# A change to a kernel

A Trainium2 kernel in raw Bass. Each change is traced through the code before it is run; then its result is given, and at the end why.

## The inputs

From the reference program:

~~~python
kernel_name = 'mk_seq_preln_d2_jaxref_r8_2521b6'
~~~

The reference program's inputs, by name, type and shape:

~~~text
L0_attn_x: float32 [2, 1024, 128]
L0_attn_w_qkv: float32 [384, 128]
L0_attn_w_proj: float32 [128, 128]
L0_attn_b_proj: float32 [128]
L0_attn_w_dwc: float32 [128, 3]
L0_attn_b_dwc: float32 [128]
L0_ffn_router_w: float32 [8, 128]
L0_ffn_w1: float32 [8, 128, 512]
L0_ffn_w2: float32 [8, 512, 128]
L1_attn_Wa: float32 [128, 128]
L1_attn_Wx: float32 [128, 128]
L1_attn_ba: float32 [128]
L1_attn_bx: float32 [128]
L1_attn_Lam: float32 [128]
L1_ffn_router_scale: float32 [128]
L1_ffn_router_w: float32 [128, 8]
L1_ffn_gating_w: float32 [8, 2, 256, 128]
L1_ffn_linear_w: float32 [8, 256, 128]
L1_ffn_per_expert_scale: float32 [8]
~~~

## The kernel

This version passes the check below. Parts that the changes do not touch are left out, as marked.

~~~python
import concourse.bass as bass
from concourse import mybir
from contextlib import ExitStack
BATCH, SEQ, CH = 2, 1024, 128
TOKENS = BATCH * SEQ
P = 128
TILES = TOKENS // P
TG = 4
GROUPS = TILES // TG
GT = TG * P
BT = TILES // BATCH
BG = GROUPS // BATCH
# ... lines 13 to 17 left out
EXPERTS, TOP = 8, 2
HID0, HID1 = 512, 256
SLOT_TILES = TOKENS * TOP // P + EXPERTS - 1
PEEL, STEPS = 3, 6
ROUNDS = (SLOT_TILES - PEEL - 1) // STEPS
# ... lines 23 to 25 left out
DUMP_TILES = SLOT_TILES - TOKENS * TOP // P + 1
# ... lines 27 to 29 left out
CHUNK = 1024
WCOLS = EXPERTS * (HID0 + HID0 + 2 * HID1 + HID1)
CHUNKS = WCOLS // CHUNK
LOW_POOL = 5
CHUNKS0 = EXPERTS * 2 * HID0 // CHUNK
# ... lines 35 to 37 left out
def two_layers(nc, x, wqkv, wproj, cols, rows, wpack, wa, wx, out, upto=99):
# ... lines 39 to 46 left out
    with ctx:
# ... lines 48 to 53 left out
        XNT = sb("XNT", [P, GROUPS, GT])
        BQ = sb("BQ", [P, 2, GROUPS, GT])
# ... lines 56 to 77 left out
        PAD = sb("PAD", [P, XW])
        IOTA8 = sb("IOTA8", [P, EXPERTS])
        EBASE = sb("EBASE", [P, EXPERTS])
        JIDX = sb("JIDX", [P, SLOT_TILES])
# ... lines 82 to 110 left out
        TE = sb("TE", [P, 2, SLOT_TILES * EXPERTS])
        TR = sb("TR", [P, 3, SLOT_TILES])
        TBL = sb("TBL", [P, 2, 2, SLOT_TILES], i32)
# ... lines 114 to 116 left out
        META = sb("META", [P, 2, SLOT_TILES, 2])
# ... lines 118 to 133 left out
        def part(c, low):
            at = (c if c < CHUNKS0 else c - CHUNKS0) * CHUNK
            if at < UP_COLS:
                at += low * UP_COLS
                return W[:, at:at + CHUNK]
            pairs = W[:, 2 * at:2 * (at + CHUNK)].rearrange("p (n two c) -> p n two c", two=2, c=CH)
            return pairs[:, :, low, :]
        def chunk(c):
            at = (c if c < CHUNKS0 else c - CHUNKS0) * CHUNK
# ... lines 143 to 145 left out
        names = """x0 x1 x2 x3 wqkv wproj small wawx const dest wraw0 wraw1 whi wlo dumped out
# ... lines 147 to 151 left out
        for n in """stats aggr ve rstd norm xs0 xs1 xs2 xt xh xl h1 gel h ht hh hl y ys yo0 yo1 yo2
# ... lines 153 to 161 left out
        def tile(c, i):
            return c if i is None else i * STEPS + c
        def column(c, i):
            return slice(c, c + 1) if i is None else bass.ds(i * STEPS + c, 1)
        def dma_count(c, i):
            return 16 * (c // 3 + 1) if i is None else (i * (STEPS // 3) + (c // 3 + 1)) * 16
        def pipeline(engine, step):
            for c in range(PEEL):
                step(c, None)
            with engine.Fori(0, ROUNDS) as i:
                for c in range(PEEL, PEEL + STEPS):
                    step(c, i)
            for c in range(LAST, SLOT_TILES):
                step(c, None)
        def sp_ffn(sp, l):
            B, RB = l * SLOT_TILES, l * 16 * (SLOT_TILES // 3)
            sp.wait_ge(s[f"padrow_{l}"], 1)
            for e in range(EXPERTS):
                r = sp.value_load(CNTI[0:1, l, 0, e:e + 1], min_val=e * REG, max_val=e * REG + TOKENS)
                sp.dma_start(slots_d[l][bass.ds(r, P), :], PAD[:, :]).then_inc(s[f"pads_{l}"], 16)
            sp.wait_ge(s[f"table_{l}"], 1)
            sp.wait_ge(s[f"scat_{l}"], 16 * TILES * TOP)
            sp.wait_ge(s[f"pads_{l}"], 16 * EXPERTS)
            def load(c, i):
                row = sp.value_load(TBL[0:1, l, 0, column(c, i)], min_val=0, max_val=XROWS - P)
                if c >= 3:
                    sp.wait_ge(s["meta"], tile(c, i) + (B - 2))
                sp.dma_start(XS[c % 3][:, :], slots_d[l][bass.ds(row, P), :]).then_inc(s[f"xs{c % 3}"], 16)
            pipeline(sp, load)
            for u in range(3):
                sp.wait_ge(s[f"yo{u}"], RB + 16 * (SLOT_TILES // 3))
            for g in range(GROUPS):
                for k in range(TOP):
                    r0 = k * TOKENS + g * GT
                    sp.dma_start(BQ[:, k, g].rearrange("p (t c) -> p t c", t=TG),
                                 ys_d[l][r0:r0 + GT, :].rearrange("(t p) c -> p t c", p=P)
                                 ).then_inc(s[f"yl{g}_{l}"], 16)
        @block.sync
        def _(sp):
            for g in range(GROUPS):
                sp.dma_start(X[:, g * TG:(g + 1) * TG, :], x_v[:, g * TG:(g + 1) * TG, :]
                             ).then_inc(s[f"x{g}"], 16)
                if g == 0:
                    sp.dma_start(WQKV[:, :], wqkv).then_inc(s["wqkv"], 16)
            def weights(first, end):
                for c in range(first, end):
                    if c >= 2:
                        sp.wait_ge(s["whi"], c - 1)
# ... lines 210 to 221 stand in the diff
            if upto >= 4:
                weights(CHUNKS0 + 2, CHUNKS)
            if upto >= 5:
                sp_ffn(sp, 1)
            if upto < 4:
                sp.wait_ge(s["wawx"], 32)
            done = {1: "x1a", 2: "x1a", 3: "res_0", 4: "xc"}.get(upto, "res_1")
            for g in range(GROUPS):
                sp.wait_ge(s[done], g + 1)
                sp.dma_start(out_v[:, g * TG:(g + 1) * TG, :], X[:, g * TG:(g + 1) * TG, :]
                             ).then_inc(s["out"], 16)
            sp.wait_ge(s["out"], 16 * GROUPS)
        def pool_rstd(pool, l, g):
            sl = slice(g * TG, (g + 1) * TG)
            pool.wait_ge(s["ve"], l * GROUPS + g + 1)
            nc.gpsimd.tensor_tensor(RSTD[:, l, sl], VE[:, l, sl], NEGHALF[:, :], ALU.pow
                                    ).then_inc(s["rstd"], 1)
        def pool_rms(pool, b):
            sl = slice(b * BT, (b + 1) * BT)
            pool.wait_ge(s["mse_1"], b + 1)
            nc.gpsimd.tensor_tensor(RSTD[:, 4, sl], VE[:, 4, sl],
                                    NEGHALF[:, 0:1].to_broadcast([P, BT]), ALU.pow).then_inc(s["rms_1"], 1)
        def pool_scatter(pool, l, b, tiles):
            pool.wait_ge(s[f"slot_{l}"], b + 1)
            pool.wait_ge(s[f"row_{l}"], b + 1)
            pool.wait_ge(s[f"copy_{l}"], b + 1)
            for t in range(b * BT + tiles.start, b * BT + tiles.stop):
                for k in range(TOP):
                    nc.gpsimd.indirect_dma_start(
                        slots_d[l][:, :], bass.IndirectOffsetOnAxis(SL[:, l, t, k:k + 1], 0),
                        PB[:, k, t, :], None, bounds_check=XROWS - 1, oob_is_err=False
                    ).then_inc(s[f"scat_{l}"], 16)
        def pool_ffn(pool, l):
            B, RB = l * SLOT_TILES, l * 16 * (SLOT_TILES // 3)
            def send(c, i):
                if c >= 3:
                    pool.wait_ge(s[f"yo{c % 3}"], dma_count(c - 3, i) + RB)
                pool.sem_inc(s["ysfree"], 1)
                pool.wait_ge(s["yrow"], tile(c, i) + (B + 1))
                pool.sem_inc(s["sent"], 1)
                nc.gpsimd.indirect_dma_start(
                    ys_d[l][:, :], bass.IndirectOffsetOnAxis(YROW[c % 3][:, :], 0),
                    YS[c % 3][:, :], None, bounds_check=TOP * TOKENS - 1, oob_is_err=False
                ).then_inc(s[f"yo{c % 3}"], 16)
            pipeline(pool, send)
        def pool_sum(pool, l, g):
            pool.wait_ge(s[f"yl{g}_{l}"], 16 * TOP)
            nc.gpsimd.tensor_tensor(Q[:, g], Q[:, g], K[:, g], ALU.add).then_inc(s[f"sum_{l}"], 1)
        @block.gpsimd
        def _(pool):
            g_ = nc.gpsimd
            c = [0]
            def const(ins, wait=True):
                c[0] += 1
                ins.then_inc(s["const"], 1)
                if wait:
                    pool.wait_ge(s["const"], c[0])
            const(g_.memset(NEGHALF[:, :], -0.5), False)
            const(g_.memset(ONES[:, :], 1.0), False)
            const(g_.memset(IDENT[:, :], 0.0), False)
            const(g_.memset(NLOWER[:, :], -1.0), False)
            const(g_.memset(RESET[:, :, :], 1.0), False)
            const(g_.memset(HEADM[:, :], 1.0), False)
            const(g_.memset(PAD[:, :], 0.0))
            const(g_.affine_select(out=IDENT[:, :], in_=IDENT[:, :], compare_op=ALU.not_equal, fill=1.0,
                                   base=0, pattern=[[-1, P]], channel_multiplier=1), False)
            const(g_.affine_select(out=NLOWER[:, :], in_=NLOWER[:, :], compare_op=ALU.is_ge, fill=0.0,
                                   base=0, pattern=[[-1, P]], channel_multiplier=1), False)
            const(g_.memset(RESET[:, :, 0:1], 0.0), False)
            hm = HEADM[:, :].rearrange("p (h d) -> p h d", d=HD)
            const(g_.affine_select(out=hm, in_=hm, compare_op=ALU.is_ge, fill=0.0,
                                   base=0, pattern=[[-HD, HEADS], [0, HD]], channel_multiplier=1))
            const(g_.affine_select(out=hm, in_=hm, compare_op=ALU.is_ge, fill=0.0,
                                   base=HD - 1, pattern=[[HD, HEADS], [0, HD]], channel_multiplier=-1), False)
            const(g_.memset(PAD[:, CH:CH + 1], float(NO_ROW)), False)
            for b in range(BATCH):
                const(g_.memset(O[:, b, 0:1], 0.0), False)
                const(g_.memset(O[:, b, SEQ + 1:SEQ + 2], 0.0), False)
            const(g_.memset(EPSC[:, :], FOCUS_EPS), False)
            const(g_.iota(IOTA8[:, :], pattern=[[1, EXPERTS]], base=0, channel_multiplier=0,
                          allow_small_or_imprecise_dtypes=True), False)
            const(g_.iota(EBASE[:, :], pattern=[[REG, EXPERTS]], base=0, channel_multiplier=0,
                          allow_small_or_imprecise_dtypes=True), False)
            const(g_.iota(JIDX[:, :], pattern=[[1, SLOT_TILES]], base=0, channel_multiplier=0,
                          allow_small_or_imprecise_dtypes=True))
            assert c[0] == NC_TOTAL, c[0]
            for g in range(GROUPS):
                pool_rstd(pool, 0, g)
            wl = [0]
            def low(n, end=LOW_POOL):
                for _ in range(n):
                    k = wl[0]
                    if k >= end:
                        return
                    wl[0] += 1
                    pool.wait_ge(s["whi"], k + 1)
                    g_.tensor_tensor(part(k, 1), chunk(k), part(k, 0).bitcast(f32), ALU.subtract
                                     ).then_inc(s["wlo"], 1)
            pool.wait_ge(s["bias"], 1)
            for g in range(GROUPS):
                pool.wait_ge(s["norm"], TG * (g + 1))
                g_.tensor_tensor(X[:, g * TG:(g + 1) * TG, :], X[:, g * TG:(g + 1) * TG, :],
                                 BIAS[:, 0:CH].unsqueeze(1).to_broadcast([P, TG, CH]), ALU.add
                                 ).then_inc(s["xb"], 1)
                low(1)
            if upto < 2:
                low(CHUNKS0)
            if upto >= 2:
                pool_rstd(pool, 1, 0)
                pool_rstd(pool, 1, 1)
                pool.wait_ge(s["o"], GROUPS)
                g_.iota(PB[:, :, :, CH:CH + 1].rearrange("p k t a -> p k (t a)"),
                        pattern=[[TOKENS, TOP], [P, TILES]], base=0, channel_multiplier=1,
                        allow_small_or_imprecise_dtypes=True).then_inc(s["dest"], 1)
                low(1)
                pool.wait_ge(s["dest"], 1)
                pool_scatter(pool, 0, 0, range(0, 2))
                pool_rstd(pool, 1, 2)
                pool_rstd(pool, 1, 3)
                pool_scatter(pool, 0, 0, range(2, BT))
                pool_scatter(pool, 0, 1, range(BT))
            if upto >= 3:
                pool_ffn(pool, 0)
                if upto == 3:
                    for g in range(GROUPS):
                        pool_sum(pool, 0, g)
            if upto >= 4:
                for b in range(BATCH):
                    for g in range(b * BG, (b + 1) * BG):
# ... lines 351 to 363 stand in the diff
                pool_scatter(pool, 1, 0, range(2, 3))
                pool_rms(pool, 1)
                pool_scatter(pool, 1, 0, range(3, BT))
                pool_scatter(pool, 1, 1, range(BT))
                pool_ffn(pool, 1)
                for g in range(GROUPS):
                    pool_sum(pool, 1, g)
        def act_copy(act, dst, src, sm):
            nc.scalar.activation(dst, src, ACT.Copy).then_inc(s[sm], 1)
        def act_turned(act, l, g):
            act.wait_ge(s[f"nT_ps_{l}"], g + 1)
            act_copy(act, XNT[:, g], turn_bank[l][g][:, :], f"nT_{l}")
        def act_second(act, l, b):
            sl = slice(b * BT, (b + 1) * BT)
            act.wait_ge(s["norm"], (2 * l + 1) * TILES + BT * (b + 1))
            act_copy(act, PB[:, 1, sl, 0:CH], PB[:, 0, sl, 0:CH], f"copy_{l}")
        def act_exps(act, l, b):
            sl = slice(b * BT, (b + 1) * BT)
            act.wait_ge(s[f"exps_{l}"], b + 1)
            nc.scalar.activation(EX[:, l, sl], EX[:, l, sl], ACT.Exp).then_inc(s[f"ex_{l}"], 1)
        def act_ffn(act, l):
            B, RB = l * SLOT_TILES, l * 16 * (SLOT_TILES // 3)
            F = HID0 if l == 0 else HID1
            def first(c, i):
                act.wait_ge(s["xt"], tile(c, i) + (B + 1))
                act_copy(act, XH[c % 3][:, :], bank[0][:, 0:P], "xh")
            def gelu(c, i):
                act.wait_ge(s["h1"], tile(c, i) + (B + 1))
                if l == 0:
                    nc.scalar.activation(H[c % 3][:, :], bank[1 + c % 3][:, :], ACT.Gelu).then_inc(s["gel"], 1)
                else:
                    nc.scalar.activation(G0[c % 3][:, :], bank[1 + c % 3][:, 0:F], ACT.Gelu_apprx_tanh
                                         ).then_inc(s["gel"], 1)
            def high(c, i):
                act.wait_ge(s["ht"], tile(c, i) + (B + 1))
                act_copy(act, HH[c % 3][:, 0:F], bank[4 + c % 2][:, 0:F], "hh")
            def weigh_low(c, i):
                act.wait_ge(s["y"], tile(c, i) + (B + 1))
                act.wait_ge(s["ysfree"], tile(c, i) + (B + 1))
                nc.scalar.activation(YS[c % 3][:, :], bank[6 + c % 2][:, CH:2 * CH], ACT.Copy,
                                     scale=META[:, l, column(c, i), 1]).then_inc(s["ylo"], 1)
            def step(c, i):
                if c + 1 < SLOT_TILES:
                    first(c + 1, i)
                if c >= 3:
                    weigh_low(c - 3, i)
                gelu(c, i)
                if c >= 1:
                    high(c - 1, i)
            first(0, None)
            pipeline(act, step)
            weigh_low(SLOT_TILES - 3, None)
            high(SLOT_TILES - 1, None)
            weigh_low(SLOT_TILES - 2, None)
            weigh_low(SLOT_TILES - 1, None)
        @block.scalar
        def _(act):
# ... lines 421 to 427 left out
            def high(n, end=CHUNKS0):
                for _ in range(n):
                    k = wh[0]
                    if k >= end:
                        return
                    wh[0] += 1
                    act.wait_ge(s[f"wraw{k % 2}"], 16 * (k // 2 + 1))
                    act_copy(act, part(k, 0), chunk(k), "whi")
            act.wait_ge(s["bias_ps"], 1)
            act_copy(act, BIAS[:, :], bank[7][:, 0:CH + EXPERTS], "bias")
            def turned(g):
                act.wait_ge(s["xnT_ps"], g + 1)
                act_copy(act, XNT[:, g], bank[g % 2][:, :], "xnT")
            def squares(g):
                act.wait_ge(s["k"], g + 1)
                a_.activation(K[:, g], bank[2][:, :], ACT.Relu).then_inc(s["rk"], 1)
                act.wait_ge(s["rk"], g + 1)
                if g >= 2:
                    act.wait_ge(s["k3"], g - 1)
                a_.activation(SQ[:, 1, g % 2], K[:, g], ACT.Square, bias=EPSC[:, :]).then_inc(s["k2"], 1)
                act.wait_ge(s["q"], g + 1)
                a_.activation(Q[:, g], bank[4][:, :], ACT.Relu).then_inc(s["rq"], 1)
                act.wait_ge(s["rq"], g + 1)
                if g >= 2:
                    act.wait_ge(s["q3"], g - 1)
                a_.activation(SQ[:, 0, g % 2], Q[:, g], ACT.Square, bias=EPSC[:, :]).then_inc(s["q2"], 1)
            def attention_out(g):
                act.wait_ge(s["oT_ps"], g + 1)
                act_copy(act, O[:, g // 2, 1 + (g % 2) * GT:1 + (g % 2 + 1) * GT], v_bank[g][:, :],
                         "o")
            turned(0)
            for g in range(GROUPS):
                if g + 1 < GROUPS:
                    turned(g + 1)
                squares(g)
                if g < 2:
                    high(1)
            high(1)
            attention_out(0)
            attention_out(1)
            high(1)
            attention_out(2)
            high(1)
            attention_out(3)
            if upto < 2:
                high(CHUNKS0)
            if upto >= 2:
                act_turned(act, 0, 0)
# ... lines 476 to 481 stand in the diff
                act_exps(act, 0, 1)
                high(CHUNKS0)
                a_.activation(WARM[:, 0:1], EPSC[:, :], ACT.Gelu)
            if upto >= 3:
                act_ffn(act, 0)
            if upto >= 4:
                act.wait_ge(s["y"], SLOT_TILES)
# ... lines 489 to 497 stand in the diff
                                  bias=COLS[:, C_BA:C_BA + 1]).then_inc(s["r"], 1)
                    act.wait_ge(s["i_ps"], g + 1)
                    a_.activation(K[:, g], bank[4 + g % 2][:, :], ACT.Sigmoid,
                                  bias=COLS[:, C_BX:C_BX + 1]).then_inc(s["i"], 1)
                def decay(groups):
# ... lines 503 to 526 stand in the diff
                act_exps(act, 1, 1)
                high(CHUNKS, CHUNKS)
                a_.activation(WARM[:, 1:2], EPSC[:, :], ACT.Gelu_apprx_tanh)
                act_ffn(act, 1)
        def transposes(pe, dst, src, g, ln, sm_out):
            for t in range(TG):
                if ln is not None:
                    pe.wait_ge(s["norm"], ln * TILES + g * TG + t + 1)
                last = nc.tensor.transpose(dst[:, t * P:(t + 1) * P], src(t), IDENT[:, :])
            last.then_inc(s[sm_out], 1)
        def pe_turn(pe, l, g):
            if l == 1 and g >= 2:
                pe.wait_ge(s["nT_1"], g - 1)
            transposes(pe, turn_bank[l][g], lambda t: PB[:, 0, g * TG + t, 0:CH], g, 2 * l + 1, f"nT_ps_{l}")
        def pe_logits(pe, l, b):
            if l == 1:
                pe.wait_ge(s["rsc"], 1)
            rw = COLS[:, C_R0:C_R0 + EXPERTS] if l == 0 else RSC[:, :]
            for g in range(b * BG, (b + 1) * BG):
                pe.wait_ge(s[f"nT_{l}"], g + 1)
                for t in range(TG):
                    at = ((g % BG) * TG + t) * EXPERTS
                    last = nc.tensor.matmul(logit_bank[l][b][:, at:at + EXPERTS], XNT[:, g, t * P:(t + 1) * P],
                                            rw, start=True, stop=True)
            last.then_inc(s[f"logit_ps_{l}"], 1)
        def pe_rank(pe, l, b):
            pe.wait_ge(s[f"sel_{l}"], b + 1)
            o = rank_bank[l][b][:, 0:BT * EXPERTS].rearrange("p (t e) -> p t e", e=EXPERTS)
            nc.tensor.matmul(o, NLOWER[:, :], M[:, l, b].rearrange("p e t -> p t e"), start=True, stop=False)
            last = nc.tensor.matmul(o, ONES[:, :], MC[:, l, b].rearrange("p e t -> p t e"), start=False, stop=(b == 0))
            if b == 1:
                before = MC[:, l, 0, :, BT - 1]
                nc.tensor.matmul(o, ONES[:, :], before.unsqueeze(1).to_broadcast([P, BT, EXPERTS]),
                                 start=False, stop=True)
                n = rank_bank[l][b][:, BT * EXPERTS:(BT + 1) * EXPERTS]
                nc.tensor.matmul(n, ONES[:, :], before, start=True, stop=False)
                last = nc.tensor.matmul(n, ONES[:, :], MC[:, l, 1, :, BT - 1], start=False, stop=True)
            last.then_inc(s[f"rank_ps_{l}"], 1)
        def pe_ffn(pe, l):
            B, RB = l * SLOT_TILES, l * 16 * (SLOT_TILES // 3)
            F = HID0 if l == 0 else HID1
            up_h, up_l = (W[:, i * UP_COLS:(i + 1) * UP_COLS].rearrange("p (e n) -> p e n", e=EXPERTS)
                          for i in range(2))
            dn = W[:, 2 * UP_COLS:2 * UP_COLS + 2 * EXPERTS * F].rearrange("p (e k n) -> p e k n", e=EXPERTS, n=2 * CH)
            held = [pe.alloc_register(f"expert{u}_{l}") for u in range(3)]
            def fetch(c, i):
                pe.reg_load(held[c % 3], TBL[0:1, l, 1, column(c, i)])
            def expert(c):
# ... lines 575 to 596 left out
            def down(c, i):
                e = expert(c)
                pe.wait_ge(s["hl"], tile(c, i) + (B + 1))
                if c >= 2:
                    pe.wait_ge(s["ys"], tile(c, i) + (B - 1))
# ... lines 602 to 611 left out
            def step(c, i):
                if c + 1 < SLOT_TILES:
                    xpose(c + 1, i)
                else:
                    pe.wait_ge(s["xl"], B + SLOT_TILES)
# ... lines 617 to 621 left out
                if c + 1 < SLOT_TILES:
# ... lines 623 to 627 left out
            hxpose(SLOT_TILES - 1, None)
            down(SLOT_TILES - 2, None)
            down(SLOT_TILES - 1, None)
        @block.tensor
        def _(pe):
            mm = nc.tensor.matmul
            pe.wait_ge(s["const"], NC_TOTAL)
# ... lines 635 to 674 left out
            def attend(g):
                pe.wait_ge(s["kvb"], 2 * (g // 2 + 1))
                pe.wait_ge(s["q3"], g + 1)
                pe.wait_ge(s["rk"], GROUPS)
                pe.wait_ge(s["rq"], GROUPS)
                pe.wait_ge(s["xnT"], GROUPS)
# ... lines 681 to 687 left out
            def turn_out(g):
                pe.wait_ge(s["ot"], g + 1)
                pe.wait_ge(s["vr"], GROUPS - 1 + g % 2)
# ... lines 691 to 693 left out
            def output(g):
                pe.wait_ge(s["o"], 2 * (g // 2) + 2)
                pe.wait_ge(s["wk"], 3)
                pe.wait_ge(s["xnT"], GROUPS)
                if g >= 2:
                    pe.wait_ge(s["x1a"], g - 1)
                    if upto >= 2:
                        pe.wait_ge(s["nT_0"], g - 1)
                b, first = g // 2, (g % 2) * GT
                for t in range(TG):
                    for k in range(3):
                        at = first + t * P + k
                        last = mm(bank[g % 2][:, t * P:(t + 1) * P], O[:, b, at:at + P], WK[:, k, :],
                                  start=(k == 0), stop=(k == 2))
                last.then_inc(s["proj"], 1)
            turn(0)
            turn(1)
            project(0)
            turn(2)
            project(1)
            kv_sum(0)
            turn(3)
            project(2)
            kv_sum(1)
            project(3)
            attend(0)
            attend(1)
            kv_sum(2)
            turn_out(0)
            turn_out(1)
            kv_sum(3)
            output(0)
            output(1)
            attend(2)
            attend(3)
            turn_out(2)
            turn_out(3)
            if upto >= 2:
                pe_turn(pe, 0, 0)
                pe_turn(pe, 0, 1)
                pe_logits(pe, 0, 0)
            output(2)
            if upto >= 2:
                pe_rank(pe, 0, 0)
            output(3)
            if upto >= 2:
                pe_turn(pe, 0, 2)
                pe_turn(pe, 0, 3)
                pe_logits(pe, 0, 1)
                pe_rank(pe, 0, 1)
            if upto >= 3:
# ... lines 745 to 762 stand in the diff
                        pe.wait_ge(s["xc"], g - 1)
# ... lines 764 to 779 stand in the diff
                pe_rank(pe, 1, 1)
                pe_ffn(pe, 1)
        def ln_stats(v, l, g, src):
            for t in range(g * TG, (g + 1) * TG):
                nc.vector.bn_stats(ST[:, l, t], src(t)).then_inc(s["stats"], 1)
            for t in range(g * TG, (g + 1) * TG):
                v.wait_ge(s["stats"], l * TILES + t + 1)
                nc.vector.bn_aggr(MV[:, l, t], ST[:, l, t]).then_inc(s["aggr"], 1)
            v.wait_ge(s["aggr"], l * TILES + TG * (g + 1))
            sl = slice(g * TG, (g + 1) * TG)
            nc.vector.tensor_scalar_add(VE[:, l, sl], MV[:, l, sl, 1], LN_EPS).then_inc(s["ve"], 1)
        def ln_norm(v, l, g, src, dst):
            v.wait_ge(s["rstd"], l * GROUPS + g + 1)
            for t in range(g * TG, (g + 1) * TG):
                nc.vector.tensor_scalar(dst(t), src(t), MV[:, l, t, 0:1], RSTD[:, l, t:t + 1],
                                        ALU.subtract, ALU.mult).then_inc(s["norm"], 1)
        def dve_mse(v, b):
            sl = slice(b * BT, (b + 1) * BT)
            v.wait_ge(s["rstd"], 3 * GROUPS + BG * (b + 1))
            ve = VE[:, 4, sl]
            nc.vector.tensor_tensor(ve, MV[:, 3, sl, 1], RSTD[:, 3, sl], ALU.mult).then_inc(s["msq"], 1)
            v.wait_ge(s["msq"], 2 * b + 1)
            nc.vector.tensor_tensor(ve, ve, RSTD[:, 3, sl], ALU.mult).then_inc(s["msq"], 1)
            v.wait_ge(s["msq"], 2 * b + 2)
            nc.vector.tensor_scalar_add(ve, ve, RMS_EPS).then_inc(s["mse_1"], 1)
        def dve_route(v, l, b, chain):
            V = nc.vector
            sl = slice(b * BT, (b + 1) * BT)
            def link(ins):
                chain[0] += 1
                ins.then_inc(s[f"chain_{l}"], 1)
                v.wait_ge(s[f"chain_{l}"], chain[0])
            def plain(ins):
                chain[0] += 1
                ins.then_inc(s[f"chain_{l}"], 1)
            logit = logit_bank[l][b][:, 0:BT * EXPERTS].rearrange("p (t e) -> p t e", e=EXPERTS)
            v.wait_ge(s[f"logit_ps_{l}"], b + 1)
            V.tensor_copy(LG[:, l, sl], logit).then_inc(s[f"lg_{l}"], 1)
            v.wait_ge(s[f"lg_{l}"], b + 1)
            for t in range(b * BT, (b + 1) * BT):
                plain(V.max(V8[:, l, t], LG[:, l, t]))
            v.wait_ge(s[f"chain_{l}"], chain[0])
            for t in range(b * BT, (b + 1) * BT):
                plain(V.max_index(I8[:, l, t], V8[:, l, t], LG[:, l, t]))
            v.wait_ge(s[f"chain_{l}"], chain[0])
            link(V.tensor_copy(IF[:, l, sl], I8[:, l, sl, 0:TOP]))
            full = [P, BT, TOP, EXPERTS]
            link(V.tensor_tensor(OH[:, l, sl], IOTA8[:, :].unsqueeze(1).unsqueeze(1).to_broadcast(full),
# ... lines 828 to 890 left out
        def dve_table(v, l, chain):
# ... lines 892 to 903 left out
            full = [P, SLOT_TILES, EXPERTS]
# ... lines 905 to 915 left out
        def dve_ffn(v, l):
            B, RB = l * SLOT_TILES, l * 16 * (SLOT_TILES // 3)
# ... lines 918 to 925 left out
            def weigh(c, i):
                v.wait_ge(s["ylo"], tile(c, i) + (B + 1))
                V.scalar_tensor_tensor(YS[c % 3][:, :], bank[6 + c % 2][:, 0:CH], META[:, l, column(c, i), 1],
                                       YS[c % 3][:, :], ALU.mult, ALU.add).then_inc(s["ys"], 1)
# ... lines 930 to 938 left out
            def step(c, i):
                if c + 1 < SLOT_TILES:
# ... lines 941 to 949 left out
            weigh(SLOT_TILES - 3, None)
            hlow(SLOT_TILES - 1, None)
            weigh(SLOT_TILES - 2, None)
            weigh(SLOT_TILES - 1, None)
# ... lines 954 to 959 left out
        def _(v):
# ... lines 961 to 963 left out
            v.wait_ge(s["const"], NC_TOTAL)
# ... lines 965 to 1018 left out
            norm(1)
            v.wait_ge(s["wproj"], 16)
            V.tensor_scalar_mul(WK[:, 0], WP[:, :], COLS[:, 0:1]).then_inc(s["wk"], 1)
            V.tensor_scalar_mul(WK[:, 2], WP[:, :], COLS[:, 2:3]).then_inc(s["wk"], 1)
            V.scalar_tensor_tensor(WK[:, 1], WP[:, :], COLS[:, 1:2], WP[:, :], ALU.mult, ALU.add
                                   ).then_inc(s["wk"], 1)
            norm(2)
            features(0)
            stats(3)
            norm(3)
            features(1)
            features(2)
            kv_block(0)
            attended(0)
            attended(1)
            features(3)
            kv_block(1)
            projected(0)
            projected(1)
            pbrow = lambda t: PB[:, 0, t, 0:CH]
            def stats_in(l, g, done, n):
                v.wait_ge(s[done], n)
                ln_stats(v, l, g, xrow)
            def low(first, end):
                for k in range(first, end):
                    v.wait_ge(s["whi"], k + 1)
                    v.wait_ge(s["wlo"], k)
                    V.tensor_tensor(part(k, 1), chunk(k), part(k, 0).bitcast(f32), ALU.subtract
                                    ).then_inc(s["wlo"], 1)
            if upto < 2:
                attended(2)
                attended(3)
                projected(2)
                projected(3)
            if upto >= 2:
                chain = [0]
                stats_in(1, 0, "x1a", 1)
                stats_in(1, 1, "x1a", 2)
                attended(2)
                attended(3)
                ln_norm(v, 1, 0, xrow, pbrow)
                ln_norm(v, 1, 1, xrow, pbrow)
                dve_route(v, 0, 0, chain)
                dve_weights(v, 0, 0, chain)
                dve_slots(v, 0, 0, chain)
                projected(2)
                projected(3)
                stats_in(1, 2, "x1a", 3)
# ... lines 1067 to 1077 stand in the diff
                    for g in range(GROUPS):
                        dve_residual(v, 0, g)
            if upto >= 4:
                v.wait_ge(s["y"], SLOT_TILES)
                low(CHUNKS0, CHUNKS0 + 2)
                def norm3(g):
                    ln_norm(v, 2, g, xrow, lambda t: XN[:, t, :])
                for b in range(BATCH):
                    for g in range(b * BG, (b + 1) * BG):
                        dve_residual(v, 0, g)
                        stats_in(2, g, "res_0", g + 1)
                    for g in range(b * BG, (b + 1) * BG):
                        norm3(g)
                def carried(g):
                    v.wait_ge(s["alam"], 1)
                    v.wait_ge(s["e"], g + 1)
                    V.tensor_scalar_mul(Q[:, g], Q[:, g], ALAM[:, :]).then_inc(s["at"], 1)
                    v.wait_ge(s["at"], g + 1)
                    at = Q[:, g].rearrange("p (t c) -> p t c", t=TG)
                    V.tensor_tensor(XN[:, g * TG:(g + 1) * TG], at, at, ALU.mult).then_inc(s["t2"], 1)
                def recurrence(g):
                    v.wait_ge(s["sq"], g + 1)
                    v.wait_ge(s["ix"], g + 1)
                    V.tensor_tensor(K[:, g], K[:, g], XN[:, g * TG:(g + 1) * TG].rearrange("p t c -> p (t c)"),
                                    ALU.mult).then_inc(s["bt"], 1)
                    v.wait_ge(s["bt"], g + 1)
                    v.wait_ge(s["at"], g + 1)
                    if g:
                        v.wait_ge(s["yscan"], g)
                    b, first = g // 2, 1 + (g % 2) * GT
                    V.tensor_tensor_scan(O[:, b, first:first + GT], Q[:, g], K[:, g],
                                         0.0 if g % 2 == 0 else O[:, b, first - 1:first],
                                         ALU.mult, ALU.add).then_inc(s["yscan"], 1)
                def added(g):
                    v.wait_ge(s["yT"], g + 1)
                    V.tensor_tensor(X[:, g * TG:(g + 1) * TG, :],
                                    bank[6 + g % 2][:, :].rearrange("p (t c) -> p t c", t=TG),
                                    X[:, g * TG:(g + 1) * TG, :], ALU.add).then_inc(s["xc"], 1)
                carried(0)
                carried(1)
                recurrence(0)
                recurrence(1)
            if upto == 4:
                carried(2)
                carried(3)
                for g in (2, 3):
                    recurrence(g)
                for g in range(GROUPS):
                    added(g)
                low(CHUNKS0 + 2, CHUNKS)
            if upto >= 5:
                chain = [0]
                added(0)
                stats_in(3, 0, "xc", 1)
                added(1)
                stats_in(3, 1, "xc", 2)
                ln_norm(v, 3, 0, xrow, pbrow)
                ln_norm(v, 3, 1, xrow, pbrow)
# ... lines 1136 to 1146 stand in the diff
                stats_in(3, 3, "xc", 4)
                ln_norm(v, 3, 2, xrow, pbrow)
                ln_norm(v, 3, 3, xrow, pbrow)
                dve_mse(v, 1)
                dve_route(v, 1, 1, chain)
                dve_weights(v, 1, 1, chain)
                dve_slots(v, 1, 1, chain)
                dve_table(v, 1, chain)
                low(CHUNKS0 + 2, CHUNKS)
                dve_ffn(v, 1)
                for g in range(GROUPS):
                    dve_residual(v, 1, g)
NC_TOTAL = 21
_INS = ["x", "wqkv", "wproj", "cols", "rows", "wpack", "wa", "wx"]
def layout(i):
    import numpy as np
    c = np.ascontiguousarray
    cols = np.concatenate([
        i["L0_attn_w_dwc"], i["L0_attn_b_dwc"][:, None], i["L1_attn_ba"][:, None], i["L1_attn_bx"][:, None],
        i["L1_attn_Lam"][:, None], i["L1_ffn_router_scale"][:, None], i["L0_ffn_router_w"].T,
        i["L1_ffn_router_w"]], axis=1)
    rows = np.concatenate([i["L0_attn_b_proj"], i["L1_ffn_per_expert_scale"]])[None, :]
    w1 = i["L0_ffn_w1"].transpose(1, 0, 2).reshape(P, -1)
    w2 = i["L0_ffn_w2"].reshape(EXPERTS, HID0 // P, P, CH).transpose(2, 0, 1, 3).reshape(P, -1)
    gate = i["L1_ffn_gating_w"].transpose(3, 0, 1, 2).reshape(P, -1)
    lin = i["L1_ffn_linear_w"].reshape(EXPERTS, HID1 // P, P, CH).transpose(2, 0, 1, 3).reshape(P, -1)
    return {"x": c(i["L0_attn_x"]), "wqkv": c(i["L0_attn_w_qkv"].T), "wproj": c(i["L0_attn_w_proj"].T),
            "cols": c(cols), "rows": c(rows), "wpack": c(np.concatenate([w1, w2, gate, lin], axis=1)),
            "wa": c(i["L1_attn_Wa"]), "wx": c(i["L1_attn_Wx"])}
def kernel(**inputs):
    import numpy as _np
    import concourse.bacc as _bacc
    from concourse import mybir as _mybir
    from concourse.bass_utils import run_bass_kernel_spmd as _run
    nc = _bacc.Bacc("TRN2", target_bir_lowering=False, num_devices=1)
    laid = layout({k: _np.asarray(v) for k, v in inputs.items()})
    args = [nc.dram_tensor(f"in_{n}", laid[n].shape, _mybir.dt.from_np(laid[n].dtype), kind="ExternalInput").ap()
            for n in _INS]
    out = nc.dram_tensor("out_0", (BATCH, SEQ, CH), _mybir.dt.float32, kind="ExternalOutput").ap()
    two_layers(nc, *args, out, upto=UPTO)
    r = _run(nc, [{f"in_{n}": laid[n] for n in _INS}], core_ids=[0])
    return r.results[0]["out_0"]
UPTO = 5
~~~

## The check

Each version is built for the chip and then run in the instruction-level simulator with its race detector on. The run must end, and the outputs must be finite and agree with the reference within bounds. A version can fail by a data race, a semaphore race, a deadlock, NaN or inf, wrong values, a read of memory that it has not written, or a refusal by the build. The simulator fills memory that was never written with NaN and refuses most reads of bytes that still belong to an earlier tile. The race detector takes semaphore waits and drains, with what follows from them, as order. Queue order serves between TensorE's matmuls and transposes, except in the row-tile case below; on another engine it does not order a compute instruction's write after an earlier compute instruction's read, whatever the distance. It also counts as data races, when nothing orders them, two engines on one PSUM bank and 32-partition quadrant, reads included; two matmuls from different row tiles of one tiling mode into one bank and quadrant; and two Pool instructions in which different Q7 cores both read or both write the same 16 partitions, the cores being counted from each operand's start partition. A wait on an engine's compute instruction covers its earlier compute instructions. Most reads of SBUF or PSUM bytes last written under another tensor's name are refused, padding included.

## Change 1, to the kernel above

~~~diff
--- before.py
+++ after.py
@@ -210,12 +210,13 @@
                         sp.wait_ge(s["wlo"], c - 1)
                     sp.dma_start(RAW[:, c % 2, :], wpack[:, c * CHUNK:(c + 1) * CHUNK]
                                  ).then_inc(s[f"wraw{c % 2}"], 16)
-            weights(0, CHUNKS0 + 2 if upto >= 4 else CHUNKS0)
-            sp.wait_ge(s["const"], 11)
+            weights(0, 2)
+            sp.wait_ge(s["const"], NC_TOTAL)
             for l in range(2):
                 for d in range(DUMP_TILES):
                     sp.dma_start(slots_d[l][DUMP + d * P:DUMP + (d + 1) * P, :], PAD[:, :]
                                  ).then_inc(s["dumped"], 16)
+            weights(2, CHUNKS0 + 2 if upto >= 4 else CHUNKS0)
             sp.wait_ge(s["dumped"], 16 * 2 * DUMP_TILES)
             if upto >= 3:
                 sp_ffn(sp, 0)
@@ -351,13 +352,20 @@
                         pool_sum(pool, 0, g)
                     for g in range(b * BG, (b + 1) * BG):
                         pool_rstd(pool, 2, g)
-                for g in range(GROUPS):
+                def gated_in(g):
                     pool.wait_ge(s["i"], g + 1)
                     g_.tensor_tensor(K[:, g], K[:, g], XNT[:, g], ALU.mult).then_inc(s["ix"], 1)
+                gated_in(0)
+                gated_in(1)
+            if upto == 4:
+                gated_in(2)
+                gated_in(3)
             if upto >= 5:
                 pool_rstd(pool, 3, 0)
                 pool_rstd(pool, 3, 1)
                 pool_rms(pool, 0)
+                gated_in(2)
+                gated_in(3)
                 pool_scatter(pool, 1, 0, range(0, 2))
                 pool_rstd(pool, 3, 2)
                 pool_rstd(pool, 3, 3)
@@ -476,6 +484,7 @@
                 act_turned(act, 0, 1)
                 act_second(act, 0, 0)
                 act_exps(act, 0, 0)
+                high(2)
                 act_turned(act, 0, 2)
                 act_turned(act, 0, 3)
                 act_second(act, 0, 1)
@@ -489,9 +498,10 @@
                 high(2, CHUNKS)
                 act.wait_ge(s["small"], 32)
                 a_.activation(ALAM[:, :], COLS[:, C_LAM:C_LAM + 1], ACT.Sigmoid).then_inc(s["alam"], 1)
-                def gates(g):
+                def turned_in(g):
                     act.wait_ge(s["t3_ps"], g + 1)
                     act_copy(act, XNT[:, g], bank[g % 2][:, :], "t3")
+                def gates(g):
                     act.wait_ge(s["res_0"], g + 1)
                     act.wait_ge(s["r_ps"], g + 1)
                     a_.activation(Q[:, g], bank[2 + g % 2][:, :], ACT.Sigmoid,
@@ -503,24 +513,32 @@
                     for g in groups:
                         act.wait_ge(s["r"], g + 1)
                         a_.activation(Q[:, g], Q[:, g], ACT.Exp, scale=-float(np.log(8.0))).then_inc(s["e"], 1)
+                def scale_in(groups):
                     for g in groups:
                         act.wait_ge(s["t2"], g + 1)
                         a_.activation(XN[:, g * TG:(g + 1) * TG], XN[:, g * TG:(g + 1) * TG],
                                       ACT.Sqrt, scale=-1.0, bias=ONES[:, 0:1]).then_inc(s["sq"], 1)
+                turned_in(0)
+                turned_in(1)
                 gates(0)
                 gates(1)
                 decay((0, 1))
+                scale_in((0, 1))
+                turned_in(2)
+                turned_in(3)
                 gates(2)
                 gates(3)
                 decay((2, 3))
-                high(2, CHUNKS)
             if upto == 4:
+                scale_in((2, 3))
                 high(CHUNKS, CHUNKS)
             if upto >= 5:
                 act_turned(act, 1, 0)
                 act_turned(act, 1, 1)
                 act_second(act, 1, 0)
                 act_exps(act, 1, 0)
+                scale_in((2, 3))
+                high(2, CHUNKS)
                 act_turned(act, 1, 2)
                 act_turned(act, 1, 3)
                 act_second(act, 1, 1)
@@ -745,18 +763,16 @@
                 pe_ffn(pe, 0)
             if upto >= 4:
                 pe.wait_ge(s["wawx"], 32)
-                for g in range(GROUPS):
+                def turned_in(g):
                     if g >= 2:
                         pe.wait_ge(s["t3"], g - 1)
                     transposes(pe, bank[g % 2], lambda t: XN[:, g * TG + t, :], g, 2, "t3_ps")
+                def gate_products(g):
                     pe.wait_ge(s["t3"], g + 1)
                     if g >= 2:
                         pe.wait_ge(s["i"], g - 1)
                     mm(bank[2 + g % 2][:, :], WA[:, :], XNT[:, g], start=True, stop=True).then_inc(s["r_ps"], 1)
                     mm(bank[4 + g % 2][:, :], WX[:, :], XNT[:, g], start=True, stop=True).then_inc(s["i_ps"], 1)
-                pe.wait_ge(s["ys"], SLOT_TILES)
-                pe.wait_ge(s["r"], GROUPS)
-                pe.wait_ge(s["i"], GROUPS)
                 def scanned(g):
                     pe.wait_ge(s["yscan"], g + 1)
                     if g >= 2:
@@ -764,16 +780,27 @@
                     b, first = g // 2, 1 + (g % 2) * GT
                     transposes(pe, bank[6 + g % 2], lambda t: O[:, b, first + t * P:first + (t + 1) * P], g,
                                None, "yT")
+                turned_in(0)
+                turned_in(1)
+                gate_products(0)
+                gate_products(1)
+                turned_in(2)
+                turned_in(3)
+                pe.wait_ge(s["ys"], SLOT_TILES)
                 scanned(0)
                 scanned(1)
+                gate_products(2)
+                gate_products(3)
+                pe.wait_ge(s["r"], GROUPS)
+                pe.wait_ge(s["i"], GROUPS)
                 if upto >= 5:
                     pe_turn(pe, 1, 0)
                     pe_turn(pe, 1, 1)
                     pe_logits(pe, 1, 0)
+                    pe_rank(pe, 1, 0)
                 scanned(2)
                 scanned(3)
             if upto >= 5:
-                pe_rank(pe, 1, 0)
                 pe_turn(pe, 1, 2)
                 pe_turn(pe, 1, 3)
                 pe_logits(pe, 1, 1)
@@ -1067,11 +1094,12 @@
                 stats_in(1, 3, "x1a", 4)
                 ln_norm(v, 1, 2, xrow, pbrow)
                 ln_norm(v, 1, 3, xrow, pbrow)
+                low(LOW_POOL, LOW_POOL + 2)
                 dve_route(v, 0, 1, chain)
                 dve_weights(v, 0, 1, chain)
                 dve_slots(v, 0, 1, chain)
                 dve_table(v, 0, chain)
-                low(LOW_POOL, CHUNKS0)
+                low(LOW_POOL + 2, CHUNKS0)
             if upto >= 3:
                 dve_ffn(v, 0)
                 if upto == 3:
@@ -1136,11 +1164,11 @@
                 dve_mse(v, 0)
                 carried(2)
                 carried(3)
-                recurrence(2)
-                recurrence(3)
                 dve_route(v, 1, 0, chain)
                 dve_weights(v, 1, 0, chain)
                 dve_slots(v, 1, 0, chain)
+                recurrence(2)
+                recurrence(3)
                 added(2)
                 stats_in(3, 2, "xc", 3)
                 added(3)
~~~

### Trace

1. The hunks in order.
- SP: `weights(0, 2)`, then `const` at `NC_TOTAL` in place of 11, the dumps, then `weights(2, 10)`. Touches RAW, PAD, slots_d, `wraw*`, `dumped`.
- Pool: `gated_in(0..1)` early, `gated_in(2..3)` after `pool_rms(pool, 0)`. Touches K, XNT, `i`, `ix`.
- ACT layer 0: `high(2)` after `act_exps(act, 0, 0)`. Touches W, RAW, `whi`.
- ACT layer 1: `turned_in`, `gates`, `decay`, `scale_in` split; groups 2 and 3 are scaled after `act_exps(act, 1, 0)`, and `high(2, CHUNKS)` follows that.
- PE: `turned_in`/`gate_products` split around `scanned(0..1)`; waits on `ys`, `r`, `i` moved; `pe_rank(pe, 1, 0)` before `scanned(2)`.
- DVE: `low(5, 7)` before `dve_route(v, 0, 1, chain)`; `recurrence(2..3)` after `dve_slots(v, 1, 0, chain)`.

2. Dump reads of PAD. Is PAD complete at the new wait? Counting the `const` calls: six memsets, PAD is the 7th, four more reach 11, the second `hm` select is the 12th, and `PAD[:, CH:CH + 1]` is the 13th. Four O memsets give 17, EPSC 18, three iotas 21. A threshold of 11 would miss the PAD column this early, but the hunk waits for 21, the full total. Both PAD writes are covered.

3. Weight chunks. CHUNKS0 = 8192/1024 = 8, CHUNKS = 14. Load c waits `whi` and `wlo` at c-1. ACT makes `whi` 1 and 2 in the group loop, then 3, 4, 5; the new `high(2)` makes 6 and 7 and needs loads 5 and 6. Load 6 needs `whi` 5 and `wlo` 5. Pool supplies `wlo` 1 to 4 in its bias loop and 5 in the `low(1)` after the `dest` iota, which waits for `o` 4 and `whi` 5; both are issued by ACT before `high(2)`. Pool's `pool_rstd(pool, 1, 1)` before it needs only DVE statistics of `x1a` 2. No cycle there.

4. DVE `low(5, 7)`: k=5 waits `whi` 6 and `wlo` 5; k=6 waits 7 and 6. Does DVE reach it without something that ACT does only after `high(2)`? Before it DVE needs `exps`/`ex` for b=0 (earlier on ACT) and `projected(2..3)`, whose PE `output` waits `nT_0` 1 and 2, also earlier. Load 7 needs 6 and 6, met by k=5. ACT's k=7 follows `act_exps(act, 0, 1)`, and DVE's `low(7, 8)` follows `dve_table`. Load 9 needs `whi` 8 and `wlo` 8, reached before `dve_ffn`. RAW reuse keeps its two waits, and the `wlo` increments stay sequential because DVE waits `wlo` at k before each.

5. Later chunks. Loads 10 and 11 need `whi`/`wlo` 9 and 10, produced by `high(2, CHUNKS)` just after `y` and `low(8, 10)`. So the moved `high(2, CHUNKS)` for k=10, 11 finds its loads. Load 12 needs `wlo` 11 from DVE's `low(10, 14)`, after `dve_table`; nothing before that needs load 12.

6. PE gates, banks. `turned_in(2)` writes bank 0 after `t3` 1; `turned_in(3)` writes bank 1 after `t3` 2: the copies that read groups 0 and 1 have ended. `gate_products(2)` writes banks 2 and 4 after `i` 1, and ACT's `i` follows its `r` read; `gate_products(3)` does banks 3 and 5 after `i` 2. The `ys` wait still precedes `scanned(0)`, the first use of banks 6 and 7. The `r`, `i` waits at 4 used to stand before `scanned(0)`; they protect banks 2 to 5, not 6 and 7, and still precede `pe_turn(pe, 1, 0)`.

7. Circular waits at groups 0 and 1. PE's `gate_products(2)` is behind `scanned(1)`, needing `yscan` 2. DVE `recurrence(1)` needs `sq` 2, `ix` 2. ACT `scale_in((0, 1))` needs `t2` 2 from `carried(1)`, which needs `e` 2 from `decay((0, 1))`; all come ahead of `gates(2)`, which needs `r_ps` 3. Pool's `gated_in(1)` needs `i` 2. The chain runs forward only.

8. Groups 2 and 3. DVE: `added(0..1)`, statistics, `ln_norm(3, 0..1)` after Pool's `pool_rstd(3, 0..1)`, mse, then `carried(2..3)` after `e` 3 and 4. ACT reaches those from `r_ps` 3 and 4, after `yscan` 2. DVE then routes. PE turns, makes logits and now `pe_rank(pe, 1, 0)`, which waits `sel_1` 1; `dve_slots` therefore gets its rank before PE waits for `yscan` 3 in `scanned(2)`. ACT's `scale_in((2, 3))` follows `act_exps(act, 1, 0)`, whose `exps_1` comes from DVE before `recurrence(2)`. Pool's `gated_in(2)` precedes the scatters, so `ix` 3 and 4 do not depend on slots. `pool_rstd(3, 2)` needs `added(2)`, after `yT` 3. No loop.

9. Is `rank_bank[1][0]` in a bank still being read? Its index is left out. At `pe_rank`, `t3` 4, `r` 4, `i` 4 have been waited for, `nT_1` 2 closes the turn banks, and `sel_1` puts DVE after its reads of `yT` 1, 2 and of the logits. All eight banks are thus free of readers. After it, `scanned(2)` waits `yscan` 3, which DVE gives after `dve_slots` read the rank. The Trainium skill's PSUM page calls for guarding PSUM by bank × quadrant; these waits do so for whichever bank it is.

10. XNT reuse: may `act_turned(act, 1, 0)` overwrite XNT[0] while Pool reads it? `nT_ps_1` 1 follows `norm`, which follows `rstd` from Pool, issued after `gated_in(1)`; DVE also waited `ix` 2. For XNT[2] and XNT[3], `recurrence(2..3)` waits `ix` 3 and 4, ahead of `added(2)` and the norms that `pe_turn(pe, 1, 2)` needs. PE's own reads of XNT[2] in `gate_products` precede its later transposes. The overwrite is ordered.

11. XN and Q, K. `carried(2)` overwrites XN[2] after `e` 3, reached from `r_ps` 3, after `t3_ps` 3: the transposes of XN[2] have ended. `scale_in` waits `t2`, `recurrence` waits `sq`. The later BQ loads for layer 1 wait `table_1`, given by DVE after the recurrences. New Pool and ACT operands are SBUF or permitted PSUM reads with unchanged shapes; no space is added.

12. Closures: `gated_in`, `scale_in`, `turned_in`, `gate_products` take g as a parameter, and are defined under `upto >= 4`, true for UPTO = 5.

13. No fault was found. The riskiest new arrangement is the crossing of `recurrence(2..3)` with routing, closed by `pe_rank(pe, 1, 0)` preceding `scanned(2)` and by `ix` 3 and 4 coming before the scatters. The forecast is a pass; what remains open is the omitted bodies of the routing functions.

Verdict before the run: it passes the check (chance of passing: 90 in 100).

### Result

The version passed the check.

## Why change 1 passed

A near version failed with a data race:

~~~text
RaceCondition: Single-core race (core 0)
READ(PAD) without proper synchronization with prior op WRITE(PAD) which is Pool instruction #18, but this READ is only synchronized with Pool instructions through #16. The current op is SDMA packets on HWDGE queue of SP (qSPDynamicHW) engines 0,1,2,3,4,5,6,7,8,9,10,11,12,13,14,15 (#7 on engine 0).
Prior Instruction I-944 :  PL Memset out=[dt.float32@PAD_set+128:[[130, 128], [1, 1]]] mode=Const constant=1233125376  update:S[s_const]++1
[cut]
~~~

From that version to this one:

~~~diff
--- before.py
+++ after.py
@@ -212,5 +212,5 @@
                                  ).then_inc(s[f"wraw{c % 2}"], 16)
             weights(0, 2)
-            sp.wait_ge(s["const"], 11)
+            sp.wait_ge(s["const"], NC_TOTAL)
             for l in range(2):
                 for d in range(DUMP_TILES):
~~~

The easiest place to break is the first dump. With `weights(0, 2)` ahead of it, SP reads PAD early: loads 0 and 1 skip the `if c >= 2` waits, so the `const` wait is all that orders the dump after Pool. PAD is written twice, as the 7th `const` instruction (`memset(PAD[:, :], 0.0)`) and as the 13th (`memset(PAD[:, CH:CH + 1], float(NO_ROW))`). `sp.wait_ge(s["const"], NC_TOTAL)` waits for 21, so it covers both.

The near version differs in that one line, with 11. Its message names the missed pair: a PAD write at `PAD_set+128`, one column, Pool instruction #18, against an SP DMA read synchronized only through #16. That gap of two is 13 against 11, and CH is 128.

The starting kernel also had 11. There `weights(0, CHUNKS0 + 2 ...)` ran first, and load 2 waited `wlo` 1, which Pool gives only after its whole `const` block; by the check's rule, a wait on an engine's compute instruction covers its earlier compute instructions. Moving the dumps removed that cover. The rule on unordered accesses comes from the check and the message.

The reordering of the gates, scans and routing holds by the printed waits, except where routing bodies are left out.

On a chip. No chip run of this version is shown, and a pass in the simulator leaves that open.

The trace in hindsight. The forecast was right. Step 2 decided it: it counted PAD's column as the 13th `const` instruction and saw that 11 "would miss the PAD column this early", which the near version's message confirms.

Step 12 is false in one item: "`gated_in`, `scale_in`, `turned_in`, `gate_products` take g as a parameter". `scale_in` is `def scale_in(groups)` and loops over g inside; its closure is still sound.

Steps 8 and 9 rested on left-out lines for where `exps_1` and `sel_1` are raised, where `dve_slots` reads the rank, and which bank `rank_bank[1][0]` is. The pass settles those doubts for the simulator only. Step 13 named the recurrence and routing crossing as riskiest; the run shown ties the nearest failure to the PAD wait instead.

To carry over. When a DMA is moved ahead of other work on its queue, list the waits that work carried, and recount the remaining semaphore threshold against every write to the DMA's source buffer, including a later write to a single column.
